# A change to a kernel

A Trainium2 kernel in raw Bass. Each change is traced through the code before it is run; then its result is given, and at the end why.

## The inputs

From the reference program:

~~~python
kernel_name = 'mk_seq_postln_d1_jaxref_r8_218c4b'
~~~

The reference program's inputs, by name, type and shape:

~~~text
L0_attn_x: float32 [16, 256, 128]
L0_attn_ln0_w: float32 [128]
L0_attn_ln0_b: float32 [128]
L0_attn_ln1_w: float32 [128]
L0_attn_ln1_b: float32 [128]
L0_attn_ln2_w: float32 [128]
L0_attn_ln2_b: float32 [128]
L0_attn_time_decay: float32 [128]
L0_attn_time_first: float32 [128]
L0_attn_tmk: float32 [128]
L0_attn_tmv: float32 [128]
L0_attn_tmr: float32 [128]
L0_attn_Wk: float32 [128, 128]
L0_attn_Wv: float32 [128, 128]
L0_attn_Wr: float32 [128, 128]
L0_attn_Wo: float32 [128, 128]
L0_attn_cmk: float32 [128]
L0_attn_cmr: float32 [128]
L0_attn_Wfk: float32 [512, 128]
L0_attn_Wfr: float32 [128, 128]
L0_attn_Wfv: float32 [128, 512]
L0_ffn_Ws1: float32 [128, 512]
L0_ffn_bs1: float32 [512]
L0_ffn_Ws2: float32 [256, 128]
L0_ffn_bs2: float32 [128]
L0_ffn_We1: float32 [12, 128, 768]
L0_ffn_be1: float32 [12, 768]
L0_ffn_We2: float32 [12, 384, 128]
L0_ffn_be2: float32 [12, 128]
L0_ffn_Wr: float32 [128, 12]
L0_ffn_br: float32 [12]
~~~

## The kernel

This version passes the check below. Parts that the changes do not touch are left out, as marked.

~~~python
import concourse.bass as bass
from concourse import mybir
from contextlib import ExitStack
def build(nc, x, out, vecs, rows, sqw, wfk, wfv, wrt, ws1, ws2, we1, we2, be1, be2, bs2):
    F32, BF16 = mybir.dt.float32, mybir.dt.bfloat16
    I32, U32 = mybir.dt.int32, mybir.dt.uint32
    ALU = mybir.AluOpType
    ACT = mybir.ActivationFunctionType
    AX = mybir.AxisListType
    ds = bass.ds
    B, T, C = x.shape
    P = 128
    N = B * T
    NT = N // P
    CT = 4
    CH = NT // CT
# ... lines 17 to 19 left out
    HR = we2.shape[1]
    HK = HR // P
    H1 = 2 * HR
    HF = wfk.shape[1] // P
    HS = ws2.shape[0] // P
    K = 2
# ... lines 26 to 32 stand in the diff
    NQ = NJ // JB
    x_v = x.rearrange("b t c -> (b t) c").rearrange("(n p) c -> p n c", p=P)
# ... lines 35 to 42 stand in the diff
            return ctx.enter_context(nc.sbuf_tensor(name, shape, dt))
        def sem(name):
            return ctx.enter_context(nc.semaphore(name))
        x_all = sb("x_all", [P, NT, C])
        x0_all = sb("x0_all", [P, NT, C])
        xnT_all = sb("xnT_all", [P, N])
# ... lines 49 to 64 left out
        NB = (E * C + C) // P
        braw = sb("braw", [P, NB])
        bleft = sb("bleft", [P, NB])
        bleft2 = sb("bleft2", [P, NB])
        bpart = [sb(f"bpart{n}", [P, NB], BF16) for n in range(3)]
# ... lines 70 to 73 left out
        tile_bias = sb("tile_bias", [P, H1 // P, TILES])
# ... lines 75 to 81 left out
        ones_bf = sb("ones_bf", [P, P], BF16)
# ... lines 83 to 85 left out
        lane_f = sb("lane_f", [P, P])
        part_i = sb("part_i", [P, 1], I32)
        part_f = sb("part_f", [P, 1])
# ... lines 89 to 152 left out
        slot = sb("slot", [P, K, NT])
# ... lines 154 to 158 left out
        owner_f = sb("owner_f", [1, TILES])
        owner = sb("owner", [1, TILES + U])
        GROUPS = TILES // U
# ... lines 162 to 164 left out
        assert LOW * BITS < 24 and (SPAN - LOW) * BITS < 24 and SPAN * BITS < 32
# ... lines 166 to 169 left out
        packed = sb("packed", [1, GROUPS], I32)
        oh_lane = [sb(f"oh_lane{b}", [P, JB, P], BF16) for b in range(2)]
        oh_tile = [sb(f"oh_tile{b}", [P, JB, TILES], BF16) for b in range(2)]
# ... lines 173 to 178 stand in the diff
        ash = sb("ash", [P, HS, W])
        routing_buffers = ExitStack()
        def scratch(name, shape, dt=F32):
# ... lines 182 to 184 left out
        pick = [scratch(f"pick{k}", [P, NT, E]) for k in range(K)]
        lg2 = scratch("lg2", [P, NT, E])
        sel = scratch("sel", [P, NT, E], BF16)
        tot = scratch("tot", [P, E, NT])
        incl = scratch("incl", [P, E, NT])
# ... lines 190 to 201 stand in the diff
        fo = [ash[:, m, :].rearrange("p (n c) -> p n c", c=C) for m in range(2)]
        fst = [sb(f"fst{m}", [P, CT, 6]) for m in range(2)]
        fmv = [sb(f"fmv{m}", [P, CT, 2]) for m in range(2)]
# ... lines 205 to 208 left out
        banks = [ctx.enter_context(nc.psum_tensor(f"bank{i}", [P, 512], F32)) for i in range(8)]
        pk, pv, pr, pT, pf0, pf1, pkv, po = banks
        pf = (pf0, pf1)
        s = {}
        for n in ("w_loaded mix_w_ready x_loaded consts pool_consts edges scaled "
# ... lines 214 to 220 stand in the diff
        first_block = ExitStack()
        block = first_block.enter_context(nc.Block())
        @block.sync
        def _(sp):
            sp.dma_start(x_all[:, 0:CT, :], x_v[:, 0:CT, :]).then_inc(s["x_loaded"], 16)
            sp.dma_start(rows_sb[:, :], rows.partition_broadcast(P)).then_inc(s["w_loaded"], 16)
            sp.dma_start(v_sb[:, :], vecs).then_inc(s["w_loaded"], 16)
            sp.dma_start(sq_sb[:, :, :], sqw.rearrange("s p c -> p s c")).then_inc(s["w_loaded"], 16)
            sp.dma_start(wfk_sb[:, :], wfk).then_inc(s["w_loaded"], 16)
            sp.dma_start(wfv_sb[:, :, :], wfv.rearrange("(j p) c -> p j c", p=P)).then_inc(s["w_loaded"], 16)
            sp.dma_start(wrt_sb[:, :], wrt).then_inc(s["w_loaded"], 16)
            with sp.Fori(1, CH) as c:
                sp.wait_ge(s["x_loaded"], c * 16)
                sp.dma_start(x_all[:, ds(c * CT, CT), :], x_v[:, ds(c * CT, CT), :]).then_inc(s["x_loaded"], 16)
            for to, of in ((be1_sb[:, :], be1),
                           (braw[:, 0:B2], be2.rearrange("e h -> (e h)").rearrange("(p a) -> p a", a=B2)),
                           (braw[:, B2:NB], bs2.rearrange("(p a) -> p a", a=NB - B2)),
# ... lines 238 to 240 left out
                sp.dma_start(to, of).then_inc(s["expert_w_loaded"], 16)
            with sp.Fori(0, CH) as c:
                sp.wait_ge(s["xn_ready"], c + 1)
                sp.dma_start(table_v[:, ds(c * CT, CT), :], xnc[:, :, :]).then_inc(s["table_written"], 16)
                sp.wait_ge(s["xnT_ready"], c + 1)
                sp.dma_start(xnT_all[:, ds(c * W, W)], xnTc[:, :]).then_inc(s["xnT_kept"], 16)
# ... lines 247 to 263 left out
        def _(v):
# ... lines 265 to 275 left out
            def prepare():
                v.wait_ge(s["w_loaded"], 6 * 16)
                nv.tensor_scalar(dec[:, 1:2], col(CMR), -1.0, 1.0, ALU.mult, ALU.add)
                nv.tensor_scalar(dec[:, 2:5], v_sb[:, TMK:TMR + 1], -1.0, 1.0, ALU.mult, ALU.add).then_inc(s["scaled"], 1)
                v.wait_ge(s["scaled"], 1)
                for n in range(3):
                    nv.tensor_scalar(mixa[:, n, :], sq_sb[:, n, :], col(TMK + n), None, ALU.mult)
                    last = nv.tensor_scalar(mixb[:, n, :], sq_sb[:, n, :], dec[:, 2 + n:3 + n], None, ALU.mult)
                nv.tensor_scalar(mix2[:, 0, :], sq_sb[:, 4, :], col(CMR), None, ALU.mult)
                last = nv.tensor_scalar(mix2[:, 1, :], sq_sb[:, 4, :], dec[:, 1:2], None, ALU.mult)
                last.then_inc(s["mix_w_ready"], 1)
                v.wait_ge(s["consts"], 1)
                nv.tensor_scalar(dec[:, 0:1], dec[:, 5:6], -1.0, None, ALU.mult).then_inc(s["scaled"], 1)
# ... lines 289 to 291 left out
                nv.tensor_copy(lane_bf[:, :], lane_i[:, :])
                nv.tensor_copy(lane_f[:, :], lane_i[:, :])
                nv.tensor_copy(part_f[:, :], part_i[:, :])
# ... lines 295 to 300 stand in the diff
                    last = nv.bn_stats(bst[n][:, t, :], tiles[:, t, :])
                last.then_inc(bn, 1)
                v.wait_ge(bn, c * 2 + 1)
# ... lines 304 to 315 left out
            def stats2(c):
                after(v, "nmr2", c)
                v.wait_ge(s["x1_ready"], c + 1)
# ... lines 319 to 332 left out
            def gaps(c):
# ... lines 334 to 337 left out
                nv.scalar_tensor_tensor(by_sequence(gap[:, 1, :]), by_sequence(pk[:, :]), col(FIRST), pp[:, :, 0:T],
                                        ALU.add, ALU.subtract).then_inc(s["delta_ready"], 1)
            def weigh_v(c):
# ... lines 341 to 345 left out
                nv.tensor_tensor(new_v[:, :], new_in_output, pv[:, :], ALU.mult).then_inc(s["ev_ready"], 1)
# ... lines 347 to 365 left out
            def output(c):
# ... lines 367 to 369 left out
                nv.scalar_tensor_tensor(yT[:, :], th[:, :], 1.0, nd[:, 0, :], ALU.add, ALU.mult).then_inc(s["y_half"], 1)
                v.wait_ge(s["y_half"], c + 1)
                v.wait_ge(s["rec_ready"], c + 1)
                nv.scalar_tensor_tensor(yT[:, :], yT[:, :], 0.5, rec[:, :], ALU.mult, ALU.mult).then_inc(s["yT_ready"], 1)
            def mix(c):
                v.wait_ge(s["d2_ready"], c + 1)
                after(v, "fk_ready", c * HF)
                nv.scalar_tensor_tensor(by_sequence(xk2[:, :]), d2[:, :, :], col(CMK), h2T[:, :, 0:T],
                                        ALU.mult, ALU.add).then_inc(s["mixed2"], 1)
            def x3(c):
# ... lines 380 to 382 left out
                nv.scalar_tensor_tensor(x2c[:, :], th2[:, :], 1.0, pkv[:, :], ALU.add, ALU.mult).then_inc(s["x2_step"], 1)
# ... lines 384 to 386 left out
                nv.scalar_tensor_tensor(x3c[:, :, :].rearrange("p n c -> p (n c)"), x2c[:, :], 0.5,
                                        s13[:, :, :].rearrange("p n c -> p (n c)"),
                                        ALU.mult, ALU.add).then_inc(s["x3_ready"], 1)
            def logits(c):
                v.wait_ge(s["logits_psum"], c + 1)
                nv.tensor_tensor(lg[:, ds(c * CT, CT), :], pT[:, 0:CT * E].rearrange("p (n e) -> p n e", e=E),
                                 br_sb.unsqueeze(1).to_broadcast([P, CT, E]), ALU.add).then_inc(s["logits_ready"], 1)
            def turn(i, at):
# ... lines 395 to 400 stand in the diff
                at(4, stats3)
                at(2, states)
                at(2, carried)
# ... lines 404 to 412 left out
        def _(a):
# ... lines 414 to 416 left out
            def apply(n, to, of):
                for t in range(CT):
                    last = na.activation(to[:, t, :], of[:, t, :], ACT.Identity,
# ... lines 420 to 429 left out
            def norm2(c):
                a.wait_ge(s["nmr2"], c + 1)
                after(a, "h2_psum", c)
                apply("2", z2, x1c).then_inc(s["z2_ready"], 1)
# ... lines 434 to 443 left out
            def affine2(c):
                a.wait_ge(s["h2_psum"], c + 1)
                after(a, "mixed2", c)
                after(a, "r2_ready", c)
                na.activation(h2T[:, :, 1:T + 1], pT[:, :].rearrange("p (q t) -> p q t", t=T), ACT.Identity,
                              bias=col(LN2B), scale=col(LN2W)).then_inc(s["h2_ready"], 1)
# ... lines 450 to 464 left out
            def x1(c):
                after(a, "s13_ready", c)
                after(a, "z2_ready", c)
                a.wait_ge(s["po_ready"], c + 1)
                na.activation(x1c[:, :, :], po[:, :].rearrange("p (n c) -> p n c", c=C), ACT.Copy).then_inc(s["x1_ready"], 1)
# ... lines 470 to 477 left out
            def relu(c, j):
                a.wait_ge(s["fk_ready"], c * HF + j + 1)
                if j < 2:
                    after(a, "kv_ready", c)
                na.activation(kf[:, j, :], pf[j % 2][:, :], ACT.Relu).then_inc(s["relu_done"], 1)
            def square(c, j):
                a.wait_ge(s["relu_done"], c * HF + j + 1)
# ... lines 485 to 505 left out
        def over_deviation(g, ve, nm, rs, nmr_, mv_, step, c, ready):
            ng = nc.gpsimd
            ng.tensor_tensor(ve[:, :], mv_[:, :, 1], eps4[:, :], ALU.add)
            ng.tensor_tensor(nm[:, :], mv_[:, :, 0], minus4[:, :], ALU.mult).then_inc(step, 1)
            g.wait_ge(step, c * 2 + 1)
            ng.tensor_tensor(rs[:, :], ve[:, :], half[:, :], ALU.pow).then_inc(step, 1)
            g.wait_ge(step, c * 2 + 2)
            ng.tensor_tensor(nmr_[:, :], nm[:, :], rs[:, :], ALU.mult).then_inc(ready, 1)
        @block.gpsimd
        def _(g):
            ng = nc.gpsimd
            ng.memset(ident[:, :], 0.0).then_inc(s["pool_consts"], 1)
# ... lines 518 to 527 left out
            ng.iota(keep_i[:, :], pattern=[[-1, E]], base=E, channel_multiplier=0).then_inc(s["iotas"], 1)
# ... lines 529 to 532 left out
            def weigh0(c):
# ... lines 534 to 537 left out
                ng.tensor_tensor(z0w[:, :, :], z0[:, :, :], ln0w.unsqueeze(1).to_broadcast([P, CT, C]),
                                 ALU.mult).then_inc(s["z0w_ready"], 1)
            def shift0(c):
                g.wait_ge(s["z0w_ready"], c + 1)
                ng.tensor_tensor(x0_all[:, ds(c * CT, CT), :], z0w[:, :, :],
                                 ln0b.unsqueeze(1).to_broadcast([P, CT, C]), ALU.add).then_inc(s["x0_ready"], 1)
            def change(c):
                g.wait_ge(s["h2_ready"], c + 1)
                after(g, "mixed2", c)
                ng.tensor_tensor(d2[:, :, :], h2T[:, :, 1:T + 1], h2T[:, :, 0:T], ALU.subtract).then_inc(s["d2_ready"], 1)
            def add_new(c):
                g.wait_ge(s["nd_ready"], c + 1)
                ng.tensor_tensor(nd[:, 0, :], nd[:, 0, :], new_v[:, :], ALU.add)
                ng.tensor_tensor(nd[:, 1, :], nd[:, 1, :], new_in_output, ALU.add).then_inc(s["den_ready"], 1)
            def square(c, j):
                g.wait_ge(s["relu_done"], c * HF + j + 1)
                ng.tensor_tensor(kf[:, j, :], kf[:, j, :], kf[:, j, :], ALU.mult).then_inc(s["sq_pool"], 1)
            def residual(c):
                g.wait_ge(s["x1_ready"], c + 1)
                after(g, "x3_ready", c)
                ng.tensor_tensor(s13[:, :, :], x1c[:, :, :], x_all[:, ds(c * CT, CT), :], ALU.add).then_inc(s["s13_ready"], 1)
# ... lines 559 to 572 left out
        def _(t):
            nt = nc.tensor
# ... lines 575 to 585 left out
            def mixed(c, n, to, name):
                o = to[:, :].rearrange("p (q t) -> p q t", t=T)
                nt.matmul(o, mixa[:, n, :], hT[:, :, 1:T + 1], start=True, stop=False)
                nt.matmul(o, mixb[:, n, :], hT[:, :, 0:T], start=False, stop=True).then_inc(s[name], 1)
# ... lines 590 to 605 left out
            def turn2(c, i):
                t.wait_ge(s["z2_ready"], c + 1)
                bank_free(i, *turn2_bank(i))
                turned(z2).then_inc(s["h2_psum"], 1)
# ... lines 610 to 620 left out
            def hidden(c, j):
                if j == 0:
                    t.wait_ge(s["mixed2"], c + 1)
                after(t, "relu_done", c * HF + (j - 1))
                nt.matmul(pf[j % 2][:, :], wfk_sb[:, j * P:(j + 1) * P], xk2[:, :],
                          start=True, stop=True).then_inc(s["fk_ready"], 1)
            def receptance2(c, i):
                t.wait_ge(s["h2_ready"], c + 1)
# ... lines 629 to 643 left out
            def rwkv(c):
# ... lines 645 to 647 left out
                for n in range(CT):
                    to = po[:, n * P:(n + 1) * P]
                    nt.matmul(to, ident[:, :], x0_all[:, ds(c * CT + n, 1), :].rearrange("p a c -> p (a c)"), start=True, stop=False)
                    last = nt.matmul(to, yT[:, n * P:(n + 1) * P], sq_sb[:, 3, :], start=False, stop=True)
                last.then_inc(s["po_ready"], 1)
# ... lines 653 to 658 left out
            def turn2_bank(i):
                return ("hT_ready", i + 1), ("logits_ready", i - 3), ("xnT_ready", i - 3), ("h2_ready", i - 2)
            def turn3_bank(i):
                return ("h2_ready", i - 1), ("hT_ready", i + 1), ("logits_ready", i - 3), ("xnT_ready", i - 3)
            def router_bank(i):
                return ("xnT_ready", i - 2), ("h2_ready", i - 1), ("hT_ready", i + 1), ("logits_ready", i - 3)
# ... lines 665 to 676 left out
                at(3, router, i)
                at(0, receptance, i)
                at(1, rwkv)
# ... lines 680 to 697 stand in the diff
        sh_y, ps_map, ps_pre, ps_tot = banks[4], banks[5], banks[6], banks[7]
        first_block.close()
        experts = ctx.enter_context(nc.Block())
        @experts.sync
        def _(sp):
            sp.wait_ge(s["table_written"], CH * 16)
# ... lines 704 to 710 stand in the diff
                    sp.dma_start(bias_rows[n:n + 1, base:base + (hi - lo) * P], bpart[n][:, lo:hi]).then_inc(s2[name], 16)
            sp.wait_ge(s2["owner_ready"], 1)
            for r in range(TILES // U):
                word = sp.value_load(packed[0:1, r:r + 1])
                for m in range(U):
                    n = r * U + m
                    e = sp.snap((word >> (BITS * (m + 1))) & (2 ** BITS - 1)).with_bounds(min_val=0, max_val=E - 1)
                    if n >= U:
# ... lines 719 to 725 stand in the diff
            for m in range(YB):
                load(m, m)
            with sp.Fori(1, CH // YB) as r:
                for m in range(YB):
                    sp.wait_ge(y_loaded[m], r * 32)
                    load(r * YB + m, m)
            with sp.Fori(0, CH // 2) as r:
                for b in range(2):
                    sp.wait_ge(s2["fin_out"], r * 2 + b + 1)
                    sp.dma_start(out_v[:, ds((r * 2 + b) * CT, CT), :], fo[b][:, :, :]).then_inc(stored[b], 16)
            for b in range(2):
                sp.wait_ge(stored[b], CH // 2 * 16)
        def tiles(eng, group):
            group(0)
            with eng.Fori(1, LAST) as r:
                group(r)
            group(LAST)
        def after2(eng, name, count):
            if not (isinstance(count, int) and count <= 0):
                eng.wait_ge(name if not isinstance(name, str) else s2[name], count)
        def last_stage(eng, step):
# ... lines 747 to 750 left out
            if CH // YB > 2:
                with eng.Fori(1, CH // YB - 1) as r:
                    steps(r)
            steps(CH // YB - 1)
        def chunk_ahead(c, m, r):
            return None if isinstance(c, int) and c == CH - 1 else (c + 1, (m + 1) % YB, r + (m + 1) // YB)
        def later(c):
            return not (isinstance(c, int) and c == 0)
        @experts.gpsimd
        def _(g):
            ng = nc.gpsimd
# ... lines 762 to 775 stand in the diff
                    g.wait_ge(s2["sh_raw"], c * HS + j + 1)
                    ng.tensor_tensor(ash[:, j, :], ash[:, j, :], gsh[:, j, :], ALU.mult).then_inc(s2["sh_act"], 1)
            def shared_add(c):
                g.wait_ge(s2["sh_taken"], c + 1)
                ng.tensor_tensor(x_all[:, ds(c * CT, CT), :], x_all[:, ds(c * CT, CT), :],
                                 xn_all[:, ds(c * CT, CT), :], ALU.add).then_inc(s2["sh_added"], 1)
            shared_act(0)
            g.wait_ge(s2["xn_loaded"], 16)
# ... lines 784 to 802 stand in the diff
                over_deviation(g, fve[b], fne[b], frs[b], fnm[b], fmv[b], s2["fin_pow"], c, s2["fin_nmr"])
            def add_first(c):
                at = ds(c * CT, CT)
                g.wait_ge(s2["first_weighed"], c + 1)
                ng.tensor_tensor(x_all[:, at, :], x_all[:, at, :], y_first[:, at, :], ALU.add).then_inc(s2["first_added"], 1)
            def step(c, m, b, uses, r):
# ... lines 809 to 814 left out
            deviation(CH - 1, 1)
        @experts.vector
        def _(v):
            nv = nc.vector
            done = [0]
            def routed_by(ins):
# ... lines 821 to 833 stand in the diff
                return ap.unsqueeze(1).to_broadcast([P, n, ap.shape[1]])
            for k, of in enumerate((lg, lg2)):
                routed_by(nv.tensor_reduce(top[k][:, :], of[:, :, :], AX.X, ALU.max))
                routed_by(nv.tensor_tensor(eq[:, :, :], of[:, :, :], over(top[k][:, :], E), ALU.is_equal))
                routed_by(nv.tensor_tensor(eq[:, :, :], eq[:, :, :], under(keep_first[:, :], NT), ALU.mult))
                routed_by(nv.tensor_reduce(which[:, :], eq[:, :, :], AX.X, ALU.max))
                routed_by(nv.tensor_tensor(pick[k][:, :, :], under(keep_first[:, :], NT), over(which[:, :], E), ALU.is_equal))
                if k == 0:
                    routed_by(nv.scalar_tensor_tensor(lg2[:, :, :], pick[0][:, :, :], -1e30, lg[:, :, :], ALU.mult, ALU.add))
            nv.tensor_tensor(fall[:, :], top[1][:, :], top[0][:, :], ALU.subtract).then_inc(s2["gap_ready"], 1)
            routed_by(nv.tensor_tensor(sel[:, :, :], pick[0][:, :, :], pick[1][:, :, :], ALU.add))
            v.wait_ge(s2["totals_ready"], 1)
            routed_by(nv.tensor_copy(tot[:, :, :], ps_tot[:, 0:NT * E].rearrange("p (n e) -> p e n", e=E)))
            routed_by(nv.tensor_tensor_scan(incl[:, :, :].rearrange("p e n -> p (e n)"),
                                            scan_on[:, :, :].rearrange("p e n -> p (e n)"),
                                            tot[:, :, :].rearrange("p e n -> p (e n)"), 0.0, ALU.mult, ALU.add))
            routed_by(nv.tensor_tensor(more[:, :, :], over(incl[:, :, NT - 1], NT), under(thr_f[:, :], E), ALU.is_gt))
            routed_by(nv.tensor_reduce(ntl[:, :], more[:, :, :], AX.X, ALU.add))
            routed_by(nv.tensor_tensor_scan(cumt[:, :], scan_on[:, 0, 1:E + 1], ntl[:, :], 0.0, ALU.mult, ALU.add))
            routed_by(nv.tensor_tensor(start[:, :], cumt[:, :], ntl[:, :], ALU.subtract))
# ... lines 854 to 864 left out
            routed_by(nv.tensor_scalar(lane_s[:, :], slot_i[:, :], P - 1, None, ALU.bitwise_and))
            routed_by(nv.tensor_copy(tile_j[:, :], tile_s[:, :]))
            routed_by(nv.tensor_copy(lane_j[:, :], lane_s[:, :]))
            routed_by(nv.tensor_tensor(before[:, :, :], cumt[0:1, :].unsqueeze(1).to_broadcast([1, TILES, E]),
                                       lane_f[0:1, 0:TILES].unsqueeze(2).to_broadcast([1, TILES, E]), ALU.is_le))
            routed_by(nv.tensor_reduce(owner_f[:, :], before[:, :, :], AX.X, ALU.add))
            nv.tensor_scalar(owner_f[:, :], owner_f[:, :], float(E - 1), None, ALU.min).then_inc(s2["owner_known"], 1)
            v.wait_ge(s2["owner_known"], 1)
            nv.memset(owner[:, :], 0.0)
            for m in range(SPAN):
                last = nv.memset(places[:, m:m + 1], float(2 ** (BITS * (m if m < LOW else m - LOW))))
            routed_by(last)
            routed_by(nv.tensor_copy(owner[:, 1:TILES + 1], owner_f[:, :]))
            for lo, hi, at in ((0, U, 0), (U, SPAN, U)):
                routed_by(nv.tensor_tensor(owner_at[:, :, lo:hi], owner[:, at:at + TILES].rearrange("o (g m) -> o g m", m=U)[:, :, 0:hi - lo],
                                           places[:, lo:hi].unsqueeze(1).to_broadcast([1, GROUPS, hi - lo]), ALU.mult))
            for n, (lo, hi) in enumerate(((0, LOW), (LOW, SPAN))):
                routed_by(nv.tensor_reduce(part_of[n][:, :], owner_at[:, :, lo:hi], AX.X, ALU.add))
                routed_by(nv.tensor_copy(part_int[n][:, :], part_of[n][:, :]))
            routed_by(nv.tensor_scalar(part_int[1][:, :], part_int[1][:, :], LOW * BITS, None, ALU.logical_shift_left))
            nv.tensor_tensor(packed[:, :], part_int[0][:, :], part_int[1][:, :], ALU.bitwise_or).then_inc(s2["owner_ready"], 1)
            v.wait_ge(s2["owner_spread"], 1)
            nv.tensor_scalar(of_expert[:, :], ps_tot[0:E, 0:TILES], part_f[0:E, 0:1], None,
                             ALU.is_equal).then_inc(s2["of_expert_ready"], 1)
            def map_batch(q, b):
                after2(v, "map_used", q - 1)
                nv.tensor_tensor(oh_lane[b][:, :, :], lane_j[:, ds(q * JB, JB)].unsqueeze(2).to_broadcast([P, JB, P]),
                                 lane_bf[:, :].unsqueeze(1).to_broadcast([P, JB, P]), ALU.is_equal)
                nv.tensor_tensor(oh_tile[b][:, :, :], tile_j[:, ds(q * JB, JB)].unsqueeze(2).to_broadcast([P, JB, TILES]),
                                 lane_bf[:, 0:TILES].unsqueeze(1).to_broadcast([P, JB, TILES]),
                                 ALU.is_equal).then_inc(s2["tiles_step"], 1)
                v.wait_ge(s2["tiles_step"], q + 1)
                nv.tensor_scalar(tile_val[b][:, :, 0, :], oh_tile[b][:, :, :], part_f[:, 0:1], None, ALU.mult)
                nv.tensor_tensor(tile_val[b][:, :, 1, :], oh_tile[b][:, :, :],
                                 left_bf[:, ds(q * JB, JB)].unsqueeze(2).to_broadcast([P, JB, TILES]),
                                 ALU.mult).then_inc(s2["tiles_ready"], 1)
            def map_pair(h):
                for b in range(2):
                    map_batch(h * 2 + b, b)
# ... lines 904 to 940 stand in the diff
            v.wait_ge(s2["fall_exp"], 1)
            routed_by(nv.tensor_scalar(total[:, :], rel[:, :], 1.0, None, ALU.add))
            routed_by(nv.reciprocal(wt[0][:, :], total[:, :]))
            nv.tensor_tensor(wt[1][:, :], rel[:, :], wt[0][:, :], ALU.mult).then_inc(s2["weights_ready"], 1)
            v.wait_ge(s2["weights_ready"], 1)
            def step(c, m, b, uses, r):
                v.wait_ge(y_loaded[m], (r + 1) * 32)
                v.wait_ge(s2["first_added"], c + 1)
                after2(v, "fin_out", c - 1)
                for t in range(CT):
                    last = nv.scalar_tensor_tensor(fin[b][:, t, :], y_second[:, ds(c * CT + t, 1), :].rearrange("p a c -> p (a c)"),
                                                   wt[1][:, ds(c * CT + t, 1)],
                                                   x_all[:, ds(c * CT + t, 1), :].rearrange("p a c -> p (a c)"), ALU.mult, ALU.add)
# ... lines 954 to 965 left out
        def _(a):
            na = nc.scalar
            def shared(c):
                for j in range(HS):
                    a.wait_ge(s2["sh_gate"], c * HS + j + 1)
                    after2(a, "sh_act", (c - 1) * HS + j + 1)
                    na.activation(gsh[:, j, :], sh_ps[HS + j][:, :], ACT.Gelu, bias=col(BS1 + HS + j)).then_inc(s2["sh_gelu"], 1)
                for j in range(HS):
                    a.wait_ge(s2["sh_up"], c * HS + j + 1)
                    if j == 0:
                        after2(a, "sh_out", c)
                    na.activation(ash[:, j, :], sh_ps[j][:, :], ACT.Identity, bias=col(BS1 + j)).then_inc(s2["sh_raw"], 1)
            def shared_take(c):
                a.wait_ge(s2["sh_out"], c + 1)
                na.activation(x_all[:, ds(c * CT, CT), :], sh_y[:, :].rearrange("p (n c) -> p n c", c=C),
                              ACT.Copy).then_inc(s2["sh_taken"], 1)
            shared(0)
# ... lines 983 to 988 stand in the diff
            a.wait_ge(s2["bias_ready"], 1)
            def take_x(n):
                a.wait_ge(s2["xT_psum"], n + 1)
                after2(a, "up_ready", (n - U + 1) * HK)
                na.activation(xT[n % U][:, :], ps_x[:, 0:P], ACT.Copy).then_inc(s2["xT_ready"], 1)
            def gelu_of(n):
                for j in range(HK):
                    a.wait_ge(s2["gate_ready"], n * HK + j + 1)
                    after2(a, "act_ready", (n - 2) * HK + j + 1)
# ... lines 998 to 1004 stand in the diff
                if n + 2 < TILES:
                    take_x(n + 2)
            a.wait_ge(s2["gap_ready"], 1)
            na.activation(rel[:, :], fall[:, :], ACT.Exp, scale=1.0 / TAU).then_inc(s2["fall_exp"], 1)
            def normed(c, b, uses):
                a.wait_ge(s2["fin_nmr"], c + 1)
                after2(a, stored[b], uses * 16)
# ... lines 1012 to 1021 left out
            def step(c, m, b, uses, r):
# ... lines 1023 to 1032 left out
        def _(t):
            nt = nc.tensor
            t.wait_ge(s["expert_w_loaded"], 7 * 16)
            t.wait_ge(s["xnT_kept"], CH * 16)
# ... lines 1037 to 1043 left out
            GATE, UP = (HS, "sh_gate", "sh_gelu"), (0, "sh_up", "sh_raw")
            def shared_in(c, parts=(GATE, UP)):
                for half_, name, free in parts:
                    for j in range(HS):
                        after2(t, free, c * HS - HS + j + 1)
                        nt.matmul(sh_ps[half_ + j][:, :], ws1_sb[:, (half_ + j) * P:(half_ + j + 1) * P],
                                  xnT_all[:, ds(c * W, W)], start=True, stop=True).then_inc(s2[name], 1)
            def shared_out(c):
                t.wait_ge(s2["sh_act"], (c + 1) * HS)
                after2(t, "sh_taken", c)
                for n in range(CT):
                    for j in range(HS):
                        nt.matmul(sh_y[:, n * P:(n + 1) * P], ash[:, j, n * P:(n + 1) * P], ws2_sb[:, j, :],
                                  start=j == 0, stop=False)
                    last = biased(sh_y[:, n * P:(n + 1) * P], BS2, C)
                last.then_inc(s2["sh_out"], 1)
            def map_batch(q, b):
                t.wait_ge(s2["tiles_ready"], q + 1)
                for j in range(JB):
                    last = nt.matmul(ps_map[:, 0:2 * TILES], oh_lane[b][:, j, :],
                                     tile_val[b][:, j, :, :].rearrange("p a n -> p (a n)"),
                                     start=isinstance(q, int) and q == 0 and j == 0,
                                     stop=isinstance(q, int) and q == NQ - 1 and j == JB - 1)
                last.then_inc(s2["map_used"], 1)
            def spread_owner():
                t.wait_ge(s2["owner_known"], 1)
                nt.matmul(ps_tot[0:E, 0:TILES], ones_row[:, :], owner_f[:, :], start=True, stop=True).then_inc(s2["owner_spread"], 1)
            def bias_of_tiles():
                t.wait_ge(s2["of_expert_ready"], 1)
                for j in range(H1 // P):
                    last = nt.matmul(ps_pre[:, j * TILES:(j + 1) * TILES], be1_sb[:, j * P:(j + 1) * P], of_expert[:, :],
                                     start=True, stop=True)
                last.then_inc(s2["bias_psum"], 1)
            def turn_x(m, n, r):
                t.wait_ge(gathered[m], (r + 1) * 16)
                after2(t, "xT_ready", n)
                nt.transpose(ps_x[:, 0:P], xg[m][:, :], ident[:, :]).then_inc(s2["xT_psum"], 1)
            def experts_of(r):
                word = t.value_load(packed[0:1, ds(r, 1)])
# ... lines 1083 to 1091 stand in the diff
            def up_of(m, n):
                for j in range(HK):
                    after2(t, "act_ready", n * HK - HK + j + 1)
                    hidden(ps_a[j], m, j * P).then_inc(s2["up_ready"], 1)
            def second(m, n, e):
                t.wait_ge(s2["act_ready"], n * HK + HK)
                after2(t, "yo_ready", n)
                for j in range(HK):
# ... lines 1100 to 1106 stand in the diff
            shared_in(1, (UP,))
            t.wait_ge(s2["shared_rows_moved"], 3 * 16)
            shared_out(0)
# ... lines 1110 to 1133 stand in the diff
            t.wait_ge(s2["sh_raw"], CH * HS)
            t.wait_ge(s2["bias_ready"], 1)
# ... lines 1136 to 1159 stand in the diff
    from concourse.bass_utils import run_bass_kernel_spmd
    a = {k.removeprefix("L0_"): np.asarray(v) for k, v in inputs.items()}
    columns = [a[f"attn_{n}"] for n in ("ln1_w", "ln1_b", "ln2_w", "ln2_b", "time_decay", "time_first",
                                        "tmk", "tmv", "tmr", "cmk", "cmr")]
    columns += list(a["ffn_bs1"].reshape(-1, 128))
    arrays = {
        "x": a["attn_x"],
        "vecs": np.stack(columns, axis=1),
# ... lines 1168 to 1186 left out
~~~

## The check

Each version is built for the chip and then run in the instruction-level simulator with its race detector on. The run must end, and the outputs must be finite and agree with the reference within bounds. A version can fail by a data race, a semaphore race, a deadlock, NaN or inf, wrong values, a read of memory that it has not written, or a refusal by the build. The simulator fills memory that was never written with NaN and refuses most reads of bytes that still belong to an earlier tile. The race detector takes semaphore waits and drains, with what follows from them, as order. Queue order serves between TensorE's matmuls and transposes, except in the row-tile case below; on another engine it does not order a compute instruction's write after an earlier compute instruction's read, whatever the distance. It also counts as data races, when nothing orders them, two engines on one PSUM bank and 32-partition quadrant, reads included; two matmuls from different row tiles of one tiling mode into one bank and quadrant; and two Pool instructions in which different Q7 cores both read or both write the same 16 partitions, the cores being counted from each operand's start partition. A wait on an engine's compute instruction covers its earlier compute instructions. Most reads of SBUF or PSUM bytes last written under another tensor's name are refused, padding included.

## Change 1, to the kernel above

~~~diff
--- before.py
+++ after.py
@@ -26,7 +26,8 @@
     SLOTS = K * N
     TILES = (SLOTS + E * (P - 1)) // P
     U = 5
-    assert TILES % U == 0
+    UX = 3 * U
+    assert TILES % UX == 0
     EPS, NEG, TAU = 1e-5, -1e38, 1.5
     JB = 8
     NJ = K * NT
@@ -35,8 +36,8 @@
     out_v = out.rearrange("b t c -> (b t) c").rearrange("(n p) c -> p n c", p=P)
     table = nc.dram_tensor("token_table", (N, C), F32, kind="Internal").ap()
     table_v = table.rearrange("(n p) c -> p n c", p=P)
-    routed = nc.dram_tensor("routed_rows", (SLOTS, C), F32, kind="Internal").ap()
-    routed_v = routed.rearrange("(k n p) c -> p k n c", p=P, k=K)
+    routed = nc.dram_tensor("routed_rows", (SLOTS + P, C), F32, kind="Internal").ap()
+    routed_v = routed[0:SLOTS, :].rearrange("(k n p) c -> p k n c", p=P, k=K)
     ctx = ExitStack()
     with ctx:
         def sb(name, shape, dt=F32):
@@ -173,6 +174,7 @@
         tile_val = [sb(f"tile_val{b}", [P, JB, 2, TILES], BF16) for b in range(2)]
         row_f = sb("row_f", [P, TILES])
         row_g = sb("row_g", [P, TILES])
+        row_pad = sb("row_pad", [P, TILES])
         row_out = sb("row_out", [P, TILES], U32)
         row_in = sb("row_in", [P, TILES], U32)
         gsh = sb("gsh", [P, HS, W])
@@ -190,12 +192,11 @@
         more = scratch("more", [P, E, NT])
         before = scratch("before", [1, TILES, E])
         routing_buffers.close()
-        xg = [sb(f"xg{m}", [P, C]) for m in range(U)]
+        xg = [sb(f"xg{m}", [P, C]) for m in range(UX)]
         xT = [sb(f"xT{m}", [P, P]) for m in range(U)]
-        gi = [sb(f"gi{m}", [P, 1], U32) for m in range(U)]
-        si = [sb(f"si{m}", [P, 1], U32) for m in range(U)]
         gl = [sb(f"gl{b}", [P, HR]) for b in range(2)]
-        actT = [sb(f"actT{m}", [P, HR]) for m in range(U)]
+        UA = 3
+        actT = [sb(f"actT{m}", [P, HR]) for m in range(UA)]
         yo = [sb(f"yo{m}", [P, C]) for m in range(U)]
         w1 = [sb(f"w1_{m}", [P, H1]) for m in range(U)]
         fin = [gsh[:, m, :].rearrange("p (n c) -> p n c", c=C) for m in range(2)]
@@ -214,7 +215,7 @@
                   "bn0 bn1 bn2 bn3 pow0 pow1 pow2 pow3 nmr0 nmr1 nmr2 nmr3 "
                   "z0_ready z0w_ready x0_ready z1_ready hT_psum hT_ready k_ready v_ready r_ready "
                   "pp_ready delta_ready gaps_ready exp_ready ev_ready states_ready rec_ready s13_ready y_half nd_ready den_ready th_ready yT_ready "
-                  "po_ready x1_ready z2_ready h2_psum h2_ready d2_ready mixed2 fk_ready relu_done "
+                  "po_ready x1_ready z2_ready h2_psum h2_ready d2_ready mixed2 fk_ready relu_done split "
                   "sq_pool sq_act r2_ready th2_ready kv_ready x2_step x3_ready xn_ready xnT_psum xnT_ready "
                   "logits_psum logits_ready table_written xnT_kept expert_w_loaded iotas").split():
             s[n] = sem(n)
@@ -295,6 +296,14 @@
                 nv.tensor_copy(left_bf[:, :], left_i[:, :])
                 nv.tensor_copy(thr_f[:, :], thr_i[:, :])
                 nv.tensor_copy(keep_first[:, :], keep_i[:, :]).then_inc(s["scaled"], 1)
+            def split_biases():
+                v.wait_ge(s["expert_w_loaded"], 7 * 16)
+                for n, (of, to) in enumerate(((braw, bleft), (bleft, bleft2))):
+                    nv.tensor_copy(bpart[n][:, :], of[:, :]).then_inc(s["split"], 1)
+                    v.wait_ge(s["split"], 2 * n + 1)
+                    nv.tensor_tensor(to[:, :], of[:, :], bpart[n][:, :], ALU.subtract).then_inc(s["split"], 1)
+                    v.wait_ge(s["split"], 2 * n + 2)
+                nv.tensor_copy(bpart[2][:, :], bleft2[:, :]).then_inc(s["split"], 1)
             def stats(n, tiles, c):
                 bn = s["bn" + n]
                 for t in range(CT):
@@ -395,6 +404,8 @@
                 at(0, stats0)
                 if isinstance(i, int) and i == 0:
                     prepare()
+                if isinstance(i, int) and i == 2:
+                    split_biases()
                 at(3, stats2)
                 at(2, weigh_v)
                 at(4, x3)
@@ -680,18 +691,18 @@
             pipeline(t, turn)
         s2 = {}
         for n in ("route prefix_ready totals_ready fall_exp gap_ready rows_zero rows_moved shared_rows_moved xn_loaded "
-                  "tiles_step tiles_ready map_used map_ready rows_step owner_known owner_spread of_expert_ready bias_psum bias_ready owner_ready split "
+                  "tiles_step tiles_ready map_used rows_step owner_known owner_spread of_expert_ready bias_psum bias_ready owner_ready "
                   "sh_gate sh_up sh_gelu sh_raw sh_act sh_out sh_taken sh_added "
-                  "ready_gi xT_psum xT_ready gate_ready up_ready gelu_ready act_ready y_ready yo_ready "
+                  "rows_ready xT_psum xT_ready gate_ready up_ready gelu_ready act_ready y_ready yo_ready "
                   "weights_ready first_weighed first_added fin_sum fin_ready fin_pow fin_nmr fin_out").split():
             s2[n] = sem("e_" + n)
         YB = 4
-        gathered = [sem(f"gathered{m}") for m in range(U)]
+        gathered = [sem(f"gathered{m}") for m in range(UX)]
         scattered = [sem(f"scattered{m}") for m in range(U)]
         w1_loaded = [sem(f"w1_loaded{m}") for m in range(U)]
         y_loaded = [sem(f"y_loaded{m}") for m in range(YB)]
         stored = [sem(f"stored{m}") for m in range(2)]
-        LAST = TILES // U - 1
+        LAST = TILES // UX - 1
         ps_g, ps_a = banks[0:HK], [banks[3], banks[5], banks[6]]
         ps_y, ps_x = banks[4], banks[7]
         sh_ps = banks[0:2 * HS]
@@ -704,7 +715,7 @@
             sp.wait_ge(s["xnT_kept"], CH * 16)
             sp.dma_start(xn_all[:, :, :], table_v).then_inc(s2["xn_loaded"], 16)
             sp.wait_ge(s2["rows_zero"], 1)
-            sp.wait_ge(s2["split"], 5)
+            sp.wait_ge(s["split"], 5)
             for lo, hi, base, zeroed, name in ((B2, NB, BS2, 1, "shared_rows_moved"), (0, B2, BE2, 2, "rows_moved")):
                 sp.wait_ge(s2["rows_zero"], zeroed)
                 for n in range(3):
@@ -719,7 +730,7 @@
                         sp.wait_ge(s2["up_ready"], (n - U + 1) * HK)
                     sp.dma_start(w1[m][:, :], we1_sb[:, ds(e, 1), :].rearrange("p a h -> p (a h)")).then_inc(w1_loaded[m], 16)
             for m in range(U):
-                sp.wait_ge(scattered[m], (LAST + 1) * 16)
+                sp.wait_ge(scattered[m], TILES // U * 16)
             def load(c, m):
                 sp.dma_start(y_first[:, ds(c * CT, CT), :], routed_v[:, 0, ds(c * CT, CT), :]).then_inc(y_loaded[m], 16)
                 sp.dma_start(y_second[:, ds(c * CT, CT), :], routed_v[:, 1, ds(c * CT, CT), :]).then_inc(y_loaded[m], 16)
@@ -762,14 +773,16 @@
             ng.memset(bias_rows[:, BS2:BS2 + C], 0.0).then_inc(s2["rows_zero"], 1)
             ng.memset(bias_rows[:, 0:BS2], 0.0).then_inc(s2["rows_zero"], 1)
             def gather(n):
-                after2(g, "xT_psum", n - U + 1)
-                g.wait_ge(s2["ready_gi"], n + 1)
-                ng.indirect_dma_start(xg[n % U][:, :], None, table,
-                                      bass.IndirectOffsetOnAxis(ap=gi[n % U][:, 0:1], axis=0)).then_inc(gathered[n % U], 16)
+                if n < UX:
+                    g.wait_ge(s2["rows_ready"], 1)
+                else:
+                    g.wait_ge(s2["xT_psum"], n - UX + 1)
+                ng.indirect_dma_start(xg[n % UX][:, :], None, table,
+                                      bass.IndirectOffsetOnAxis(ap=row_in[:, n:n + 1], axis=0)).then_inc(gathered[n % UX], 16)
             def scatter(n):
                 g.wait_ge(s2["yo_ready"], n + 1)
-                ng.indirect_dma_start(routed, bass.IndirectOffsetOnAxis(ap=si[n % U][:, 0:1], axis=0), yo[n % U][:, :], None,
-                                      bounds_check=SLOTS - 1, oob_is_err=False).then_inc(scattered[n % U], 16)
+                ng.indirect_dma_start(routed, bass.IndirectOffsetOnAxis(ap=row_out[:, n:n + 1], axis=0), yo[n % U][:, :],
+                                      None).then_inc(scattered[n % U], 16)
             def shared_act(c):
                 for j in range(HS):
                     g.wait_ge(s2["sh_gelu"], c * HS + j + 1)
@@ -784,19 +797,16 @@
             with g.Fori(1, CH - 2) as c:
                 shared_act(c)
                 shared_add(c - 1)
-            shared_act(CH - 2)
-            for n in range(2):
+            for c in range(CH - 2, CH):
+                shared_act(c)
+                shared_add(c - 1)
+            shared_add(CH - 1)
+            for n in range(UX):
                 gather(n)
-            shared_add(CH - 3)
-            shared_act(CH - 1)
-            for n in range(2, U):
-                gather(n)
-            shared_add(CH - 2)
-            shared_add(CH - 1)
             for n in range(TILES):
-                if n + U < TILES:
-                    gather(n + U)
                 scatter(n)
+                if n + UX < TILES:
+                    gather(n + UX)
             def deviation(c, b):
                 g.wait_ge(s2["fin_ready"], c * 2 + 2)
                 after2(g, "fin_out", c - 1)
@@ -821,13 +831,6 @@
                 done[0] += 1
                 ins.then_inc(s2["route"], 1)
                 v.wait_ge(s2["route"], done[0])
-            v.wait_ge(s["expert_w_loaded"], 7 * 16)
-            for n, (of, to) in enumerate(((braw, bleft), (bleft, bleft2))):
-                nv.tensor_copy(bpart[n][:, :], of[:, :]).then_inc(s2["split"], 1)
-                v.wait_ge(s2["split"], 2 * n + 1)
-                nv.tensor_tensor(to[:, :], of[:, :], bpart[n][:, :], ALU.subtract).then_inc(s2["split"], 1)
-                v.wait_ge(s2["split"], 2 * n + 2)
-            nv.tensor_copy(bpart[2][:, :], bleft2[:, :]).then_inc(s2["split"], 1)
             def over(ap, n):
                 return ap.unsqueeze(2).to_broadcast([P, ap.shape[1], n])
             def under(ap, n):
@@ -904,37 +907,31 @@
             map_pair(0)
             with v.Fori(1, NQ // 2) as h:
                 map_pair(h)
-            v.wait_ge(s2["map_ready"], 1)
-            nv.tensor_scalar(row_f[:, :], ps_map[:, TILES:2 * TILES], -float(P), float(SLOTS), ALU.mult,
-                             ALU.add).then_inc(s2["rows_step"], 1)
+            v.wait_ge(s2["map_used"], NQ)
+            nv.tensor_scalar(row_f[:, :], ps_map[:, TILES:2 * TILES], -float(P), float(SLOTS), ALU.mult, ALU.add)
+            nv.tensor_scalar(row_pad[:, :], ps_map[:, TILES:2 * TILES], 0.0, part_f[:, 0:1], ALU.is_equal,
+                             ALU.mult).then_inc(s2["rows_step"], 1)
             v.wait_ge(s2["rows_step"], 1)
-            nv.tensor_tensor(row_g[:, :], row_f[:, :], ps_map[:, 0:TILES], ALU.add).then_inc(s2["rows_step"], 1)
+            nv.tensor_tensor(row_g[:, :], row_f[:, :], row_pad[:, :], ALU.add).then_inc(s2["rows_step"], 1)
             v.wait_ge(s2["rows_step"], 2)
-            nv.tensor_copy(row_out[:, :], row_g[:, :]).then_inc(s2["rows_step"], 1)
+            nv.tensor_tensor(row_out[:, :], row_g[:, :], ps_map[:, 0:TILES], ALU.add).then_inc(s2["rows_step"], 1)
             v.wait_ge(s2["rows_step"], 3)
-            nv.tensor_scalar(row_in[:, :], row_out[:, :], N - 1, None, ALU.bitwise_and).then_inc(s2["rows_step"], 1)
-            v.wait_ge(s2["rows_step"], 4)
-            for m in range(U):
-                nv.tensor_copy(gi[m][:, :], row_in[:, m:m + 1]).then_inc(s2["ready_gi"], 1)
+            nv.tensor_scalar(row_in[:, :], row_out[:, :], N - 1, None, ALU.bitwise_and).then_inc(s2["rows_ready"], 1)
             def act_of(n):
                 for j in range(HK):
                     at = slice(j * P, (j + 1) * P)
                     v.wait_ge(s2["up_ready"], n * HK + j + 1)
                     v.wait_ge(s2["gelu_ready"], n * HK + j + 1)
-                    after2(v, "y_ready", n - U + 1)
-                    nv.scalar_tensor_tensor(actT[n % U][:, at], ps_a[j][:, 0:P], tile_bias[:, j, n:n + 1], gl[n % 2][:, at],
+                    after2(v, "y_ready", n - UA + 1)
+                    nv.scalar_tensor_tensor(actT[n % UA][:, at], ps_a[j][:, 0:P], tile_bias[:, j, n:n + 1], gl[n % 2][:, at],
                                             ALU.add, ALU.mult).then_inc(s2["act_ready"], 1)
             def give_y(n):
                 after2(v, scattered[n % U], n // U * 16)
-                nv.tensor_copy(si[n % U][:, :], row_out[:, n:n + 1])
                 v.wait_ge(s2["y_ready"], n + 1)
                 nv.tensor_copy(yo[n % U][:, :], ps_y[:, 0:C]).then_inc(s2["yo_ready"], 1)
             v.wait_ge(s2["bias_ready"], 1)
             for n in range(TILES):
                 act_of(n)
-                if n + U < TILES:
-                    v.wait_ge(gathered[n % U], (n // U + 1) * 16)
-                    nv.tensor_copy(gi[n % U][:, :], row_in[:, n + U:n + U + 1]).then_inc(s2["ready_gi"], 1)
                 if n > 0:
                     give_y(n - 1)
             give_y(TILES - 1)
@@ -983,6 +980,7 @@
             with a.Fori(1, CH) as c:
                 shared(c)
                 shared_take(c - 1)
+            shared_take(CH - 1)
             a.wait_ge(s2["bias_psum"], 1)
             na.activation(tile_bias[:, :, :].rearrange("p j n -> p (j n)"), ps_pre[:, 0:H1 // P * TILES],
                           ACT.Copy).then_inc(s2["bias_ready"], 1)
@@ -998,7 +996,6 @@
                     na.activation(gl[n % 2][:, j * P:(j + 1) * P], ps_g[j][:, 0:P], ACT.Gelu,
                                   bias=tile_bias[:, HK + j, n:n + 1]).then_inc(s2["gelu_ready"], 1)
             take_x(0)
-            shared_take(CH - 1)
             take_x(1)
             for n in range(TILES):
                 gelu_of(n)
@@ -1083,9 +1080,9 @@
                 return [t.snap((word >> (BITS * m)) & (2 ** BITS - 1)).with_bounds(min_val=0, max_val=E - 1) for m in range(SPAN)]
             def hidden(to, m, off):
                 return nt.matmul(to[:, 0:P], w1[m][:, off:off + P], xT[m][:, :], start=True, stop=True)
-            def gate_of(m, n, r):
+            def gate_of(m, n, uses):
                 t.wait_ge(s2["xT_ready"], n + 1)
-                t.wait_ge(w1_loaded[m], (r + 1) * 16)
+                t.wait_ge(w1_loaded[m], (uses + 1) * 16)
                 for j in range(HK):
                     after2(t, "gelu_ready", n * HK - HK + j + 1)
                     hidden(ps_g[j], m, HR + j * P).then_inc(s2["gate_ready"], 1)
@@ -1100,7 +1097,7 @@
                     nt.matmul(ps_y[:, 0:C], actT[m][:, j * P:(j + 1) * P],
                               we2_sb[:, ds(e, 1), j, :].rearrange("p a c -> p (a c)"), start=j == 0, stop=False)
                 biased(ps_y[:, 0:C], BE2 + e * C, C).then_inc(s2["y_ready"], 1)
-            LEAD = CH - NQ // 2 - 1
+            LEAD = CH - 2
             shared_in(0)
             shared_in(1, (GATE,))
             counts()
@@ -1110,24 +1107,20 @@
             for c in range(2, LEAD):
                 shared_in(c)
                 shared_out(c - 1)
-            def pair(h, last=False):
-                shared_in(h + LEAD)
-                if isinstance(h, int) and h == 0:
-                    spread_owner()
+            def pair(h):
                 map_batch(h * 2, 0)
-                if isinstance(h, int) and h == 0:
-                    bias_of_tiles()
-                shared_out(h + LEAD - 1)
                 map_batch(h * 2 + 1, 1)
-                if last:
-                    t.wait_ge(s2["map_used"], NQ)
-                    nt.matmul(ps_tot[:, 0:1], ones_bf[:, :], ones_bf[:, 0:1], start=True, stop=True).then_inc(s2["map_ready"], 1)
+            shared_in(LEAD)
+            shared_out(LEAD - 1)
+            spread_owner()
+            shared_in(CH - 1)
+            shared_out(CH - 2)
+            bias_of_tiles()
             pair(0)
+            shared_out(CH - 1)
             with t.Fori(1, NQ // 2 - 1) as h:
                 pair(h)
-            pair(NQ // 2 - 1, last=True)
-            shared_in(CH - 1)
-            shared_out(CH - 2)
+            pair(NQ // 2 - 1)
             turn_x(0, 0, 0)
             turn_x(1, 1, 0)
             t.wait_ge(s2["sh_gelu"], CH * HS)
@@ -1136,24 +1129,24 @@
             t.wait_ge(s2["owner_ready"], 1)
             t.wait_ge(s2["rows_moved"], 3 * 16)
             def group(r):
-                e = experts_of(r)
-                for m in range(U):
-                    n = r * U + m
-                    gate_of(m, n, r)
-                    up_of(m, n)
+                for m in range(UX):
+                    if m % U == 0:
+                        e = experts_of(r * (UX // U) + m // U)
+                    n, w = r * UX + m, m % U
+                    gate_of(w, n, r * (UX // U) + m // U)
+                    up_of(w, n)
                     if isinstance(n, int) and n == 0:
-                        shared_out(CH - 1)
                         t.wait_ge(s2["sh_taken"], CH)
                     if not (isinstance(n, int) and n + 2 >= TILES):
-                        turn_x((m + 2) % U, n + 2, r + (m + 2) // U)
+                        turn_x((m + 2) % UX, n + 2, r + (m + 2) // UX)
                     if not (isinstance(n, int) and n == 0):
-                        second((m - 1) % U, n - 1, e[m])
+                        second((m - 1) % UA, n - 1, e[w])
                 return e[U]
             group(0)
             with t.Fori(1, LAST) as r:
                 group(r)
             e_end = group(LAST)
-            second(U - 1, TILES - 1, e_end)
+            second(UA - 1, TILES - 1, e_end)
 def kernel(**inputs):
     import numpy as np
     import concourse.bacc as bacc
~~~

### Trace

1. The hunks, in order.
   - `UX = 3 * U`, and the assert becomes `TILES % UX`.
   - `routed` grows by P rows; `routed_v` covers the first SLOTS rows.
   - `row_pad` is new.
   - `xg` goes to 15 buffers, `gi` and `si` go away, and `actT` goes to `UA = 3`.
   - The `split` semaphore and its five instructions move into the first block, at `i == 2`.
   - `map_ready` and `ready_gi` go, `rows_ready` comes, `gathered` has 15 entries, and `LAST` is per 15 tiles.
   - gather and scatter index `row_in` and `row_out` directly; the scatter loses its bounds check.
   - Pool does all shared work before gathering.
   - Vector forms the rows in a new way.
   - Scalar does the last `shared_take` earlier.
   - TensorE reorders the shared, owner, bias and map work, and steps in groups of 15.

2. Constants. TILES is 2*NT + E - 1. The asserts on LOW and SPAN suggest 4 bits per owner. NT = 32 and E = 12 fit (the deciding values are left out): TILES = 75, CH = 8, NQ = 8, LAST = 4, LEAD = 6, SLOTS = 8192, N = 4096. Then 75 % 15 = 0. The trial numbers below use these.

3. Is `split_biases` ever called? The stage `at(4, x3)` needs a prologue whose early trips are Python integers, so i = 2 is one. It waits for `expert_w_loaded` 112. SP issues those loads after x chunks that wait only on `x_loaded`, with no Vector dependency. Each subtract and copy waits for its producer through split values 1 to 4, and SP waits for `s["split"]` 5. `braw` is complete at 112. This move closes.

4. Indexing on TensorE. Group r, m = 0: n = 15r, word 3r, w = 0. At m = 7: word 3r+1, w = 2, `w1_loaded[2]` waits for (3r+2)*16, and n//5 = 3r+1, which matches. `e[w]` is owner[5*(3r+1)+2], which is `owner_f[n-1]` because of the shift by one. `second((m-1) % 3, n-1)` with m = 0 gives 2, and (15r-1) % 3 = 2. The end call uses 2 for tile 74, and 74 % 3 = 2. `e[U]` from word 14 is `owner_f[74]`. `turn_x((m+2) % 15, n+2, r+(m+2)//15)` at m = 13 gives buffer 0, use r+1. All match.

5. Buffer reuse. `actT[n % 3]` waits for `y_ready` n-2, the completion of second(n-3). Gather n >= 15 waits for `xT_psum` n-14, the transpose of tile n-15, which itself waited for the previous gather's full count. So `gathered[m]` never has two DMAs in flight. `yo[n % 5]` waits for `scattered` n//5*16, and SP finally waits for 15*16 on each. `si` is not needed because `row_out` is not rewritten.

6. Deadlock in the shared phase. TensorE runs shared_in(6), shared_out(5), spread_owner, shared_in(7), shared_out(6), bias_of_tiles, pair(0), shared_out(7).
   - shared_in(7) needs `sh_raw` 14, from Scalar's shared(6), which needs `sh_out` 6 from shared_out(5): issued already.
   - shared_out(6) needs `sh_act` 14 and `sh_taken` 6; Pool runs act 6, add 5, act 7, add 6, add 7.
   - Scalar's shared(7) needs `sh_out` 7, from shared_out(6).
   - pair(0) needs `tiles_ready`, which Vector gives after `owner_spread`, issued earlier.
   - shared_out(7) needs `sh_act` 16 and `sh_taken` 7, both independent of gathering.
   - Scalar's shared_take(7) then gets `sh_out` 8 and goes on to `bias_psum`.
   
   No cycle is left.

7. Deadlock in the expert phase. act_of(n) needs y_ready n-2, whose second(n-3) TensorE issues at step n-2. second(n-1) needs yo_ready n-1, from give_y(n-2), which follows act_of(n-1). Pool's gather(n+15) follows scatter(n), far ahead of its transpose at step n+13. These progress.

8. PSUM banks. Bank 5 (`ps_map`) is read until `row_out`; `rows_ready` is incremented after that, gathers follow it, and turn_x and the up matmuls follow the gathers. Vector's wait on `map_used` 8 replaces `map_ready` and sits on the last map matmul itself, which the Trainium skill's page on PSUM asks for. Bank 7 is last read as `ps_tot` before `of_expert_ready`. Bank 6 is guarded by `bias_ready`. Bank 4 is guarded by `sh_taken` 8 before second(0). Banks 0 to 3 are guarded by `sh_gelu` and `sh_raw` 16.

9. New arithmetic. A filled lane has left >= 1, so `row_pad` is 0 and the row is SLOTS - 128*left + partition, as before. An empty lane gives 8192 + lane, at most 8319, inside SLOTS + P. ANDed with 4095 it is the lane, a legal table row. Each `tensor_tensor` takes at most one PSUM input. The one pointer scalar beside an immediate is fp32. `row_f` and `row_pad` are covered by rows_step 1, `row_g` by 2, `row_out` by 3.

10. Memory aliasing. `xg` through `actT` sit over the closed scratch. Its printed tensors (`pick`, `lg2`, `sel`, `tot`, `incl`, `more`, `before`) are not seen read after `owner_ready`. `w1` loads wait for `owner_ready`, and `xg` waits for the later `rows_ready`. Growth is 5120 B for `xg` plus about 300 B, less 3072 B and 320 B: about 2 KB. The total cannot be formed.

11. Can two scatters write one DRAM row? Formerly empty lanes had row 8192 or above and were dropped by `bounds_check=SLOTS - 1`. Now tiles n and n+1 may both hold an empty lane p and both write row 8192 + p. Within one DMA the rows are distinct by lane. A scatter itself waits only for `yo_ready`, and `scattered` orders n before n+5, not before n+1. The Trainium skill's DMA page says two DMAs on one engine are not ordered. So the pad rows have unordered write pairs. Nothing reads them: `routed_v` stops at SLOTS, so values do not suffer. Whether it is reported depends on how the detector records a computed row. The passing code already has unordered scatters into `routed`, so it does not take the whole tensor for each; it either resolves rows or leaves the indirect side out. The printed lines do not settle which.

12. Forecast. Counts, waits, banks and values close. The riskiest new access is the scatter into pad rows; in values it is closed by `routed[0:SLOTS, :]`, but as an ordering matter it stays open and would be a data race if rows are resolved. The remaining doubt is SBUF space. The version more likely passes, with the race the first alternative.

Verdict before the run: it passes the check (chance of passing: 66 in 100).

### Result

The version failed with a data race.

~~~text
RaceCondition: Single-core race (core 0)
WRITE(routed_rows) without proper synchronization with prior op WRITE(routed_rows) that updates scattered4 to 64, but this WRITE only waited on scattered4 >= 48. Both are SDMA packets (numbered per (queue, engine) ring, over the whole run, in the order their producers registered them): prior is packet #53 on SWDGE queue 0 (qPoolDynamic) engine 4; current is packet #59 on SWDGE queue 0 (qPoolDynamic) engine 4: same ring (engine 4), but no packet from #53 up to (not including) #59 carries DMB or WB, and a bit on the later packet itself orders nothing before it. Remedy: DMB or WB on the earlier p [cut]
Prior Instruction I-3237 :  PL DMACopy out=[dt.float32@routed_rows_set:[[128, 8320], [1, 128]]] in=[dt.float32@yo4_set:[[128, 128], [1, 128]], dt.uint32@row_out_set+19:[[75, 128], [1, 1]], R[Pool_last_index_3235]] queue=qPoolDynamic mode=Copy oob_is_err=True cce_op=AluOpType.bypass single_packet=False ant_dge_precooked=False  update:S[scattered4]+=16
Current Instruction I-3261 :  PL DMACopy out=[dt.float32@routed_rows_set:[[128, 8320], [1, 128]]] in=[dt.float32@yo2_set:[[128, 128], [1, 128]], dt.uint32@row_out_set+22:[[75, 128], [1, 1]], R[Pool_last_index_3259]] queue=qPoolDynamic mode=Copy oob_is_err=True cce_op=AluOpType.bypass single_packet=False ant_dge_precooked=False  update:S[scattered2]+=16
~~~

## Trying a fix

Step 11 found this. The two WRITE(routed_rows) are the scatters indexed by row_out columns 19 and 22, from yo4 and yo2; scattered4 >= 48 is short of the 64 that tile 19 gives. The repair is to give every tile its own pad rows, keeping scatters unchecked and unserialised.

~~~diff
--- before.py
+++ after.py
@@ -37,5 +37,5 @@
     table = nc.dram_tensor("token_table", (N, C), F32, kind="Internal").ap()
     table_v = table.rearrange("(n p) c -> p n c", p=P)
-    routed = nc.dram_tensor("routed_rows", (SLOTS + P, C), F32, kind="Internal").ap()
+    routed = nc.dram_tensor("routed_rows", (SLOTS + TILES * P, C), F32, kind="Internal").ap()
     routed_v = routed[0:SLOTS, :].rearrange("(k n p) c -> p k n c", p=P, k=K)
     ctx = ExitStack()
@@ -908,13 +908,16 @@
             with v.Fori(1, NQ // 2) as h:
                 map_pair(h)
+            nv.tensor_scalar(row_g[:, :], lane_f[:, 0:TILES], float(P), part_f[:, 0:1], ALU.mult,
+                             ALU.add).then_inc(s2["rows_step"], 1)
+            v.wait_ge(s2["rows_step"], 1)
             v.wait_ge(s2["map_used"], NQ)
             nv.tensor_scalar(row_f[:, :], ps_map[:, TILES:2 * TILES], -float(P), float(SLOTS), ALU.mult, ALU.add)
-            nv.tensor_scalar(row_pad[:, :], ps_map[:, TILES:2 * TILES], 0.0, part_f[:, 0:1], ALU.is_equal,
-                             ALU.mult).then_inc(s2["rows_step"], 1)
-            v.wait_ge(s2["rows_step"], 1)
+            nv.scalar_tensor_tensor(row_pad[:, :], ps_map[:, TILES:2 * TILES], 0.0, row_g[:, :], ALU.is_equal,
+                                    ALU.mult).then_inc(s2["rows_step"], 1)
+            v.wait_ge(s2["rows_step"], 2)
             nv.tensor_tensor(row_g[:, :], row_f[:, :], row_pad[:, :], ALU.add).then_inc(s2["rows_step"], 1)
-            v.wait_ge(s2["rows_step"], 2)
+            v.wait_ge(s2["rows_step"], 3)
             nv.tensor_tensor(row_out[:, :], row_g[:, :], ps_map[:, 0:TILES], ALU.add).then_inc(s2["rows_step"], 1)
-            v.wait_ge(s2["rows_step"], 3)
+            v.wait_ge(s2["rows_step"], 4)
             nv.tensor_scalar(row_in[:, :], row_out[:, :], N - 1, None, ALU.bitwise_and).then_inc(s2["rows_ready"], 1)
             def act_of(n):
~~~

An empty lane p of tile n now goes to row SLOTS + 128*n + p, distinct across tiles and below SLOTS + TILES*P; filled rows are unchanged. The mask with N - 1 keeps gathers legal. The first row_g value is read after rows_step 1 and replaced after 2. The new risks are that lane_f likely holds the column index on every partition, that the DRAM tensor is larger, and that a later fault was hidden. Passing is likely. Chance of passing: 85 in 100.

The patched version passed the check.

The pass confirms that, with pad rows of their own, the scatters need neither a bounds check nor more waits; nothing of change 1 is lost. The patch cures the fault, at the price of a larger `routed` and one more Vector instruction and wait. That `lane_f` holds the column index on every partition rests on left-out lines, as the forecast's "likely" says. The patched version was not run on a chip.

## Why change 1 failed

The deciding rule, in the message and on the Trainium skill's DMA page, is that sharing a queue or engine ring does not order two DMAs' writes; the completion semaphore does. Before the change `bounds_check=SLOTS - 1, oob_is_err=False` dropped the empty lanes, so no two scatters shared a row. Pad rows are never read, so by the code the order of those writes cannot change the output. No chip run shows this.

The trace in hindsight. Step 11 found the exact kind of pair, "both write row 8192 + p", but left open whether the detector "resolves rows or leaves the indirect side out", and the forecast leaned towards a pass with no support for the second alternative. The passing kernel already issued scatters into `routed` whose completions were not ordered, with distinct valid rows. Its pass fits a detector that resolves rows, and so does the pass of the patched version, whose scatters are no better ordered but share no row.

Step 12 kept values and ordering apart and said that the ordering "stays open", yet it went on to call SBUF space "the remaining doubt" and forecast a pass. Step 11's "Nothing reads them" settles only the values, since unread bytes do not make two unordered writes ordered. No second fault showed once the pad rows were separate.

To carry over. When a scatter's dropped lanes are redirected to dummy rows, check that no two scatters in flight share a dummy row. That nobody reads the row protects the values but does not satisfy a race check on writes.
